# A change to a kernel

A Trainium2 kernel in raw Bass. Each change is traced through the code before it is run; then its result is given, and at the end why.

## The inputs

From the reference program:

~~~python
kernel_name = 'mk_conv_preact_d1_conv_nchw256_f8da57'
_drawn_inputs = setup_inputs
def setup_inputs(seed: int = 0):
    np.random.seed(seed)
    _w = jnp.asarray
    def _rec_inputs():
        import jax
        import jax.numpy as jnp
        _gk = jax.random.key(seed)
        x = 7.22e-05 + 1 * jax.random.normal(jax.random.fold_in(_gk, 1), (8, 256, 64, 64), jnp.float32)
        return x
    x = _rec_inputs()
    def _L0_conv_setup():
        import jax, jax.numpy as jnp
        import numpy as np
        H = 8
        DK = 64
        L = 64
        BN_EPS = 1e-05
        def calc_reindexing_tensor(l, Lr):
            x = jnp.arange(l)[:, None, None]
            i = jnp.arange(l)[None, :, None]
            r = jnp.arange(-(Lr - 1), Lr)[None, None, :]
            return ((i - x == r) & (jnp.abs(i - x) <= Lr)).astype(jnp.float32)
        key = jax.random.key(seed)
        ks = jax.random.split(key, 6)
        b, c, x, y = (8, 256, 64, 64)
        dim_hidden = H * DK
        return {'img': jax.random.normal(ks[0], (b, c, x, y), jnp.float32), 'w_qkv': jax.random.normal(ks[1], (dim_hidden * 3, c), jnp.float32) * 0.02, 'w_out': jax.random.normal(ks[2], (c, dim_hidden), jnp.float32) * 0.02, 'b_out': jnp.zeros((c,), jnp.float32), 'rel_rows': jax.random.normal(ks[3], (2 * L - 1, DK), jnp.float32), 'rel_columns': jax.random.normal(ks[4], (2 * L - 1, DK), jnp.float32), 'bn_gamma': jnp.ones((DK,), jnp.float32), 'bn_beta': jnp.zeros((DK,), jnp.float32)}
    _L0_conv_all = _L0_conv_setup()
    _L0_conv_in = {k: v for k, v in _L0_conv_all.items() if k in ('w_qkv', 'w_out', 'b_out', 'rel_rows', 'rel_columns', 'bn_gamma', 'bn_beta', )}
    del _L0_conv_all
    return {
        "x": x,
        "L0_conv_w_qkv": _L0_conv_in["w_qkv"],
        "L0_conv_w_out": _L0_conv_in["w_out"],
        "L0_conv_b_out": _L0_conv_in["b_out"],
        "L0_conv_rel_rows": _L0_conv_in["rel_rows"],
        "L0_conv_rel_columns": _L0_conv_in["rel_columns"],
        "L0_conv_bn_gamma": _L0_conv_in["bn_gamma"],
        "L0_conv_bn_beta": _L0_conv_in["bn_beta"],
    }
def setup_inputs(seed=0):
    import zlib
    import numpy as np
    out = dict(_drawn_inputs(seed))
    spreads = {'L0_conv_b_out': (0.0, 0.8), 'L0_conv_bn_gamma': (1.0, 0.2), 'L0_conv_bn_beta': (0.0, 0.1)}
    factors = {}
    for name, (base, spread) in spreads.items():
        noise = np.random.default_rng([zlib.crc32(name.encode()), seed]).standard_normal(out[name].shape)
        drawn = base * np.exp(spread * noise) if base else spread * noise
        out[name] = jnp.asarray(drawn.astype(out[name].dtype))
    for name, factor in factors.items():
        out[name] = (out[name] * factor).astype(out[name].dtype)
    return out
~~~

## The kernel

This version passes the check below. Parts that the changes do not touch are left out, as marked.

~~~python
from contextlib import ExitStack
import concourse.bass as bass
from concourse import mybir
F32 = mybir.dt.float32
F16 = mybir.dt.float16
ALU = mybir.AluOpType
ACT = mybir.ActivationFunctionType
AX = mybir.AxisListType
P = 128
GN_EPS = 1e-5
BN_EPS = 1e-5
TINY = 1e-30
BANKS = 5
BANK = 512
YST = 2
YSQ = 2
def attention_kernel(nc, x, w_qkv_t, w_out_t, b_out, rel_rows_t, rel_cols_t, gamma, beta,
                     ident_in, group_in, parity_in, out):
    NB, C, H, W = x.shape
    CC = C // P
    DK = rel_rows_t.shape[0]
    HID = w_out_t.shape[0]
    HP = HID // P
    PIX = H * W
    HALF = W // 2
    NT = NB * HP
    NREL = 2 * W - 1
# ... lines 28 to 30 left out
    N_BN = float(NB * (HID // DK) * PIX)
    q_dram = nc.dram_tensor("q_scratch", (NT, 2, DK, 2, 2, H * HALF), F16, kind="Internal").ap()
    y_dram = nc.dram_tensor("y_scratch", (NT, 2, HALF, 2, H, DK), F32, kind="Internal").ap()
    c_dram = nc.dram_tensor("ctx_scratch", (NT, P, DK), F32, kind="Internal").ap()
    TERMS = ((0, 0), (0, 1), (1, 0))
    KV, Q, SX, YH = 2 * 8, 8, 8, 8
    fills = []
    for hp in range(HP):
        if hp == 0:
            fills += [("kv", 0, i) for i in range(KV)]
        if hp > 0:
            fills += [("yh", hp - 1, i) for i in range(YH)]
        fills += [("q", hp, i) for i in range(Q)]
        fills += [("sx", hp, i) for i in range(SX)]
        if hp + 1 < HP:
            fills += [("kv", hp + 1, i) for i in range(KV)]
    fills += [("yh", HP - 1, i) for i in range(YH)]
    NF = len(fills)
    assert NF % BANKS == 0
    pos = {f: n for n, f in enumerate(fills)}
    after_kv = {hp: pos["kv", hp, KV - 1] for hp in range(HP)}
    with ExitStack() as top:
        def sb(name, shape, dt, c=top):
            return c.enter_context(nc.sbuf_tensor(name, list(shape), dt))
        def ps(name, shape, c=top):
            return c.enter_context(nc.psum_tensor(name, list(shape), F32))
        def sem(name, c=top):
            return c.enter_context(nc.semaphore(name))
        bank = ps("bank", [P, BANKS, BANK])
        ctx_ps = ps("ctx_ps", [P, BANK])
# ... lines 61 to 91 left out
            def _(sp):
                sp.dma_start(w_f[:, :, :], w_qkv_t.rearrange("(a p) n -> p a n", p=P)).then_inc(s_ld, 16)
                sp.dma_start(wo_f[:, :, :], w_out_t.rearrange("(a p) n -> p a n", p=P)).then_inc(s_ld, 16)
                sp.dma_start(ident[:, :], ident_in[:, :]).then_inc(s_ld, 16)
                sp.dma_start(group[:, :], group_in[:, :]).then_inc(s_ld, 16)
                sp.dma_start(parity[:, :], parity_in[:, :]).then_inc(s_ld, 16)
                for g in range(2):
                    sp.dma_start(rel_in[g * 64:g * 64 + 64, 0, :], rel_rows_t[:, :]).then_inc(s_ld, 16)
                    sp.dma_start(rel_in[g * 64:g * 64 + 64, 1, :], rel_cols_t[:, :]).then_inc(s_ld, 16)
                sp.wait_ge(s_ld, 144)
            @block.gpsimd
            def _(pool):
                pool.wait_ge(s_mx, 4)
                pool.partition_all_reduce(scale_all[:, :], mx[:, :], P, bass.bass_isa.ReduceOp.max).then_inc(s_all, 1)
                pool.memset(minus_half[:, :], -0.5).then_inc(s_all, 1)
# ... lines 107 to 142 left out
        with p1, nc.Block() as block:
# ... lines 144 to 146 left out
            k_f = sb("k_f", [P, HALF, P], F32, p1)
            p_hi = sb("p_hi", [P, HALF, P], F16, p1)
            p_lo = sb("p_lo", [P, HALF, P], F16, p1)
            VW = P + 2
            v_hi = sb("v_hi", [P, 2, HALF, VW], F16, p1)
            v_lo = sb("v_lo", [P, 2, HALF, VW], F16, p1)
# ... lines 153 to 156 left out
            yst = sb("yst", [P, YST, BANK], F32, p1)
# ... lines 158 to 161 left out
            negmax = sb("negmax", [P, P], F32, p1)
            colmax = sb("colmax", [P, 1], F32, p1)
            cden = sb("cden", [P, 1], F32, p1)
            cst = sb("cst", [P, DK], F32, p1)
# ... lines 166 to 171 left out
            filled = sem("filled", p1)
            hi_done = sem("hi_done", p1)
            freed = sem("freed", p1)
# ... lines 175 to 180 left out
            x_lo_a = sem("x_lo_a", p1)
            x_lo_b = sem("x_lo_b", p1)
            kmax_done = sem("kmax_done", p1)
            small = sem("small", p1)
            max_done = sem("max_done", p1)
            shifted = sem("shifted", p1)
            exp_done = sem("exp_done", p1)
            p_hi_done = sem("p_hi_done", p1)
            p_lo_done = sem("p_lo_done", p1)
            ctx_done = sem("ctx_done", p1)
            ctx_out = sem("ctx_out", p1)
            ctx_st = sem("ctx_st", p1)
# ... lines 193 to 196 left out
            NXC = 4
            XC = PIX // NXC
            NBN = 16 + 1 + 2 + 2 + 1 + 4 + 2
            def evacuated(b, key):
                return b * NF + (BANKS + 1 + pos[key])
            xh_kv = [t[:, :, :].rearrange("p c (k y) -> p c y k", y=HALF) for t in (x_hi, x_lo)]
            xh_q = [t[:, :, :].rearrange("p c (x g y) -> p c g x y", g=2, y=HALF) for t in (x_hi, x_lo)]
            w_kv = [t[:, :, HID:3 * HID].rearrange("p c (t n) -> p c t n", t=2) for t in (w_hi, w_lo)]
            @block.sync
            def _(sp):
                def load_x(index):
                    for c in range(CC):
                        sp.dma_start(x_f[:, c, :], x_chunks[index, c]).then_inc(x_in, 16)
                sp.sem_inc(q_st, 64)
                sp.sem_inc(ctx_st, 16)
                for s in range(YST):
                    sp.sem_inc(y_st[s], 32)
                load_x(0)
                with sp.Fori(0, NB) as b:
                    sp.wait_ge(x_lo_a, (b + 1) * NXC)
                    sp.wait_ge(x_lo_b, (b + 1) * NXC)
                    load_x((b + 1) % NB)
                    for hp in range(HP):
                        t = b * HP + hp
                        sp.wait_ge(freed, evacuated(b, ("q", hp, Q - 1)))
                        for part, src in enumerate((q_hi, q_lo)):
                            for g in range(2):
                                sp.dma_start(q_dram[t].rearrange("h d l g n -> l g d h n")[part, g],
                                             src[g * 64:g * 64 + 64, :, :, :].rearrange("p h x y -> p h (x y)")
                                             ).then_inc(q_st, 16)
                        for i in range(YH):
                            sp.wait_ge(freed, evacuated(b, ("yh", hp, i)))
                            for g in range(2):
                                sp.dma_start(
                                    y_dram[t, g, 4 * i:4 * i + 4].rearrange("y h x e -> x (y h) e"),
                                    yst[g * 64:g * 64 + 64, i % YST, :].rearrange("p (y e) -> p y e", e=DK)
                                    ).then_inc(y_st[i % YST], 16)
                        sp.wait_ge(ctx_out, t * 3 + 4)
                        sp.dma_start(c_dram[t], cst[:, :]).then_inc(ctx_st, 16)
                sp.wait_ge(q_st, 64 * (NT + 1))
                sp.wait_ge(ctx_st, 16 * (NT + 1))
                for s in range(YST):
                    sp.wait_ge(y_st[s], 32 * (NT * YH // YST + 1))
                sp.wait_ge(x_in, 16 * CC * (NB + 1))
            @block.tensor
            def _(pe):
# ... lines 243 to 247 left out
                def gn_groups(nth):
                    pe.wait_ge(bn_done, nth * NBN + 21)
                    pe.matmul(gn_ps[:, 0:4], group[:, :], mv[:, :, :].rearrange("p c k -> p (c k)"),
                              start=True, stop=True).then_inc(gn_sum, 1)
                pe.sem_inc(ctx_done, 1)
                gn_groups(0)
                with pe.Fori(0, NB) as b:
                    for n, (kind, hp, i) in enumerate(fills):
                        t = b * HP + hp
                        r = n % BANKS
                        pe.wait_ge(freed, b * NF + (n + 1))
                        if kind == "kv":
                            if hp == 0 and i == 0:
                                pe.wait_ge(x_lo_a, (b + 1) * NXC)
                                pe.wait_ge(x_lo_b, (b + 1) * NXC)
                            for j in range(2):
                                y2 = 2 * i + j
                                for c in range(CC):
                                    mm = pairs(bank[:, r, j * 256:j * 256 + 256],
                                               [s[:, c, y2] for s in xh_kv],
                                               [s[:, c, :, hp * P:hp * P + P] for s in w_kv],
                                               c == 0, c == CC - 1)
                        elif kind == "q":
                            x0, h2 = (i // 2) * 16, i % 2
# ... lines 272 to 286 left out
                        else:
                            if i == 0:
                                pe.wait_ge(freed, evacuated(b, ("sx", hp, SX - 1)))
                            for j in range(4):
                                y2 = 4 * i + j
                                for h2 in range(2):
                                    mm = pairs(bank[:, r, (2 * j + h2) * 64:(2 * j + h2) * 64 + 64],
                                               [s[:, h2 * HALF + y2, :, :].rearrange("p g x -> p (g x)") for s in (sx_hi, sx_lo)],
                                               [s[:, hp % 2, y2, h2 * 64:h2 * 64 + 64] for s in (v_hi, v_lo)],
                                               True, True)
                        mm.then_inc(filled, 1)
                        for h in range(HP):
                            if n == after_kv[h] + 2:
                                pe.wait_ge(kmax_done, (b * HP + h) * 3 + 3)
                                pe.transpose(small_ps[:, 0:P], kmax[:, :], ident[:, :]).then_inc(small, 1)
                            if n == after_kv[h] + 5:
                                pe.wait_ge(max_done, (b * HP + h) * 3 + 2)
                                pe.matmul(small_ps[:, P:2 * P], ones[:, :], diag[:, :],
                                          start=True, stop=True).then_inc(small, 1)
                        if (kind, i) == ("yh", YH - 1):
                            pe.wait_ge(p_lo_done, t * 4 + 5)
                            pe.wait_ge(ctx_out, t * 3 + 1)
                            for y2 in range(HALF):
                                for k, (a, m) in enumerate(TERMS):
                                    mm = pe.matmul(ctx_ps[:, 0:VW], (p_hi, p_lo)[a][:, y2, :],
                                                   (v_hi, v_lo)[m][:, hp % 2, y2, :],
                                                   start=(y2 == 0 and k == 0), stop=(y2 == HALF - 1 and k == 2))
                            mm.then_inc(ctx_done, 1)
                        if (kind, hp, i) == ("q", 2, 5):
                            gn_groups(b + 1)
            @block.scalar
            def _(act):
                def split_x(nth, c, piece):
                    act.wait_ge(x_norm, nth * 8 + c * NXC + piece + 1)
                    s = slice(piece * XC, piece * XC + XC)
                    act.activation(x_hi[:, c, s], x_f[:, c, s], ACT.Copy).then_inc(x_hi_done, 1)
                for m in range(8):
                    split_x(0, m // NXC, m % NXC)
                act.wait_ge(init, 4)
                with act.Fori(0, NB) as b:
                    for n, (kind, hp, i) in enumerate(fills):
                        t = b * HP + hp
                        src = bank[:, n % BANKS, :]
                        if kind == "kv" and i == 0:
                            act.wait_ge(p_lo_done, t * 4 + 1)
                        if kind == "q" and i == 0:
                            act.wait_ge(q_st, t * 64 + 64)
                        if kind == "yh":
                            act.wait_ge(sums, (t * YH + i) * 2 + 4)
                        act.wait_ge(filled, b * NF + (n + 1))
                        if kind == "kv":
                            v = src.rearrange("p (j t n) -> p j t n", j=2, t=2)
                            act.activation(k_f[:, 2 * i:2 * i + 2, :], v[:, :, 0, :], ACT.Copy)
                            act.activation(v_hi[:, hp % 2, 2 * i:2 * i + 2, 0:P], v[:, :, 1, :],
                                           ACT.Copy).then_inc(hi_done, 1)
                        elif kind == "q":
                            x0, h2 = (i // 2) * 16, i % 2
                            act.activation(q_hi[:, h2, x0:x0 + 16, :].rearrange("p x y -> p (x y)"), src,
                                           ACT.Copy).then_inc(hi_done, 1)
                        elif kind == "sx":
                            for g in range(2):
                                o = act.activation(sx_hi[:, :, g, 8 * i:8 * i + 8],
                                                   src.rearrange("p (x h) -> p h x", x=8),
                                                   ACT.Copy, scale=parity[:, g:g + 1])
                            o.then_inc(hi_done, 1)
                        else:
                            act.activation(ysq[:, i % YSQ, :], src, ACT.Square).then_inc(hi_done, 1)
                        for h in range(HP):
                            j = n - after_kv[h] - 8
                            if 0 <= j < 4:
                                c = (b * HP + h) * 4 + (j + 1)
                                act.wait_ge(shifted, c)
                                kk = k_f[:, 8 * j:8 * j + 8, :]
                                act.activation(kk, kk, ACT.Exp, scale=scale_all[:, 0:1]).then_inc(exp_done, 1)
                            j = n - after_kv[h] - 10
                            if 0 <= j < 4:
                                c = (b * HP + h) * 4 + (j + 1)
                                act.wait_ge(exp_done, c)
                                act.wait_ge(ctx_done, b * HP + (h + 1))
                                act.activation(p_hi[:, 8 * j:8 * j + 8, :], k_f[:, 8 * j:8 * j + 8, :],
                                               ACT.Copy).then_inc(p_hi_done, 1)
                        if kind in ("sx", "yh") and hp == HP - 1:
                            m = n - pos["sx", HP - 1, 0]
                            if m < 8:
                                split_x(b + 1, m // NXC, m % NXC)
            def context_out(dve, t):
                dve.wait_ge(ctx_done, t + 2)
                dve.wait_ge(ctx_st, t * 16 + 16)
                dve.reciprocal(cden[:, :], ctx_ps[:, P:P + 1]).then_inc(ctx_out, 1)
                dve.wait_ge(ctx_out, t * 3 + 2)
                for g in range(2):
                    s = slice(g * 64, g * 64 + 64)
                    dve.tensor_scalar(cst[s, :], ctx_ps[s, g * 64:g * 64 + 64], cden[s, 0:1], factors[s, 0:1],
                                      ALU.mult, ALU.mult).then_inc(ctx_out, 1)
            @block.vector
            def _(dve):
# ... lines 383 to 389 left out
                def gn_stats(nth, k):
                    c, j = k // 8, k % 8
                    if k % 8 == 0:
                        dve.wait_ge(x_in, nth * 16 * CC + 16 * CC)
                    dve.bn_stats(bn6[:, c, j, :], x_f[:, c, j * 512:j * 512 + 512]).then_inc(bn_done, 1)
                def gn_channels(nth):
                    base = nth * NBN
                    dve.wait_ge(bn_done, base + 16)
                    dve.memset(spare[:, 0:2], 0.0).then_inc(bn_done, 1)
                    for c in range(CC):
                        dve.bn_aggr(mv[:, c, :], bn6[:, c, :, :].rearrange("p a b -> p (a b)")).then_inc(bn_done, 1)
                    dve.wait_ge(bn_done, base + 19)
                    for c in range(CC):
                        dve.scalar_tensor_tensor(mv[:, c, 1:2], mv[:, c, 0:1], mv[:, c, 0:1], mv[:, c, 1:2],
                                                 ALU.mult, ALU.add).then_inc(bn_done, 1)
                def gn_scale(nth):
                    base = nth * NBN + 21
                    dve.wait_ge(gn_sum, nth + 1)
                    dve.tensor_copy(gs[:, :, :].rearrange("p c k -> p (c k)"), gn_ps[:, 0:4]).then_inc(bn_done, 1)
                    dve.wait_ge(bn_done, base + 1)
                    dve.tensor_tensor(rstd[:, :], gs[:, :, 0], gs[:, :, 0], ALU.mult).then_inc(bn_done, 1)
                    dve.wait_ge(bn_done, base + 2)
                    dve.tensor_tensor(rstd[:, :], gs[:, :, 1], rstd[:, :], ALU.subtract).then_inc(bn_done, 1)
                    dve.wait_ge(bn_done, base + 3)
                    dve.tensor_scalar(rstd[:, :], rstd[:, :], 0.0, None, ALU.max).then_inc(bn_done, 1)
                    dve.wait_ge(bn_done, base + 4)
                    dve.tensor_scalar(rstd[:, :], rstd[:, :], GN_EPS, None, ALU.add).then_inc(bn_done, 1)
                def gn_bias(nth):
                    base = nth * NBN + 21
                    dve.wait_ge(gn_root, nth + 1)
                    dve.tensor_tensor(nbias[:, :], gs[:, :, 0], rstd[:, :], ALU.mult).then_inc(bn_done, 1)
                    dve.wait_ge(bn_done, base + 6)
                    dve.tensor_scalar(nbias[:, :], nbias[:, :], -1.0, None, ALU.mult).then_inc(bn_done, 1)
                def gn_apply(nth, k):
                    c, j = k // NXC, k % NXC
                    if k == 0:
                        dve.wait_ge(bn_done, nth * NBN + NBN)
                    s = x_f[:, c, j * XC:j * XC + XC]
                    dve.tensor_scalar(s, s, rstd[:, c:c + 1], nbias[:, c:c + 1],
                                      ALU.mult, ALU.add).then_inc(x_norm, 1)
                def split_x(nth, j):
                    dve.wait_ge(x_hi_done, nth * 8 + (j + 1))
                    s = slice(j * XC, j * XC + XC)
                    dve.tensor_tensor(x_lo[:, 0, s], x_f[:, 0, s], x_hi[:, 0, s], ALU.subtract).then_inc(x_lo_a, 1)
# ... lines 434 to 439 left out
                    gn_apply(0, k)
                for j in range(NXC):
                    split_x(0, j)
                with dve.Fori(0, NB) as b:
                    for n, (kind, hp, i) in enumerate(fills):
                        t = b * HP + hp
                        src = bank[:, n % BANKS, :]
                        if kind == "yh":
                            dve.wait_ge(y_st[i % YST], (t * (YH // YST) + (i // YST + 1)) * 32)
                            dve.wait_ge(sums, (t * YH + i) * 2 + 4)
                        dve.wait_ge(hi_done, b * NF + (n + 1))
                        if kind == "kv":
                            v = src.rearrange("p (j t n) -> p j t n", j=2, t=2)
                            dve.tensor_tensor(v_lo[:, hp % 2, 2 * i:2 * i + 2, 0:P], v[:, :, 1, :],
                                              v_hi[:, hp % 2, 2 * i:2 * i + 2, 0:P], ALU.subtract).then_inc(freed, 1)
                            if i % 8 == 7:
                                j = i // 8
                                dve.tensor_reduce(kmax_halves[:, j, :],
                                                  k_f[:, 16 * j:16 * j + 16, :].rearrange("p y c -> p c y"),
                                                  AX.X, ALU.max).then_inc(kmax_done, 1)
                            if i == KV - 1:
                                dve.wait_ge(kmax_done, t * 3 + 2)
                                dve.tensor_reduce(kmax[:, :], kmax_halves[:, :, :].rearrange("p y c -> p c y"),
                                                  AX.X, ALU.max).then_inc(kmax_done, 1)
                            if hp == 2:
                                gn_stats(b + 1, i)
                            if hp == 3 and i < 8:
                                gn_apply(b + 1, i)
                        elif kind == "q":
                            x0, h2 = (i // 2) * 16, i % 2
                            dve.tensor_tensor(q_lo[:, h2, x0:x0 + 16, :].rearrange("p x y -> p (x y)"), src,
                                              q_hi[:, h2, x0:x0 + 16, :].rearrange("p x y -> p (x y)"),
                                              ALU.subtract).then_inc(freed, 1)
                            if (hp, i) == (2, 3):
                                gn_channels(b + 1)
                            if (hp, i) == (2, 7):
                                gn_scale(b + 1)
                        elif kind == "sx":
                            if (hp, i) == (2, 4):
                                gn_bias(b + 1)
                            for g in range(2):
                                s = slice(8 * i, 8 * i + 8)
                                o = dve.scalar_tensor_tensor(sx_lo[:, :, g, s],
                                                             src.rearrange("p (x h) -> p h x", x=8),
                                                             parity[:, g:g + 1], sx_hi[:, :, g, s],
                                                             ALU.mult, ALU.subtract)
                            o.then_inc(freed, 1)
                        else:
                            dve.tensor_copy(yst[:, i % YST, :], src).then_inc(freed, 1)
                        for h in range(HP):
                            th = b * HP + h
                            if n == after_kv[h] + 3:
                                dve.wait_ge(small, th * 2 + 1)
                                dve.tensor_reduce(colmax[:, :], small_ps[:, 0:P], AX.X, ALU.max,
                                                  negate=True).then_inc(max_done, 1)
                                dve.wait_ge(max_done, th * 3 + 1)
                                dve.tensor_scalar(diag[:, :], ident[:, :], colmax[:, 0:1], None,
                                                  ALU.mult).then_inc(max_done, 1)
                            if n == after_kv[h] + 6:
                                dve.wait_ge(small, th * 2 + 2)
                                dve.tensor_copy(negmax[:, :], small_ps[:, P:2 * P]).then_inc(max_done, 1)
                            j = n - after_kv[h] - 11
                            if 0 <= j < 4:
                                dve.wait_ge(p_hi_done, th * 4 + (j + 1))
                                s = slice(8 * j, 8 * j + 8)
                                dve.tensor_tensor(p_lo[:, s, :], k_f[:, s, :], p_hi[:, s, :],
                                                  ALU.subtract).then_inc(p_lo_done, 1)
                        if (kind, i) == ("q", 4) and hp > 0:
                            context_out(dve, b * HP + (hp - 1))
                        if (kind, hp) in (("sx", HP - 1), ("yh", HP - 1)):
                            m = n - pos["sx", HP - 1, 0] - 1
                            if 0 <= m < NXC:
                                split_x(b + 1, m)
                    context_out(dve, b * HP + (HP - 1))
            @block.gpsimd
            def _(pool):
                def split_x(nth, j):
                    pool.wait_ge(x_hi_done, nth * 8 + (NXC + j + 1))
                    s = slice(j * XC, j * XC + XC)
                    pool.tensor_tensor(x_lo[:, 1, s], x_f[:, 1, s], x_hi[:, 1, s], ALU.subtract).then_inc(x_lo_b, 1)
                def gn_power(nth):
                    pool.wait_ge(bn_done, nth * NBN + 26)
                    pool.tensor_tensor(rstd[:, :], rstd[:, :], minus_half[:, 0:CC], ALU.pow).then_inc(gn_root, 1)
                def shift(t, j):
                    if j == 0:
                        pool.wait_ge(max_done, t * 3 + 3)
                    kk = k_f[:, 8 * j:8 * j + 8, :]
                    pool.tensor_tensor(kk, kk, negmax[:, :].unsqueeze(1).to_broadcast([P, 8, P]),
                                       ALU.add).then_inc(shifted, 1)
                def take_sums(b, hp, i):
                    u = (b * HP + hp) * YH + i
                    pool.wait_ge(freed, evacuated(b, ("yh", hp, i)))
                    pool.wait_ge(sums, u * 2 + 5)
                    pool.tensor_tensor(acc[:, 0, :], acc[:, 0, :], yst[:, i % YST, :], ALU.add).then_inc(sums, 1)
                    pool.wait_ge(sums, u * 2 + 6)
                    pool.tensor_tensor(acc[:, 1, :], acc[:, 1, :], ysq[:, i % YSQ, :], ALU.add).then_inc(sums, 1)
                pool.memset(acc[:, :, :], 0.0).then_inc(sums, 6)
                gn_power(0)
                for j in range(NXC):
                    split_x(0, j)
                with pool.Fori(0, NB) as b:
                    for hp in range(HP):
                        if hp > 0:
                            for i in range(YH - 2):
                                take_sums(b, hp - 1, i)
                        for j in range(4):
                            shift(b * HP + hp, j)
                        if hp > 0:
                            for i in range(YH - 2, YH):
                                take_sums(b, hp - 1, i)
                        if hp == 2:
                            gn_power(b + 1)
                    for j in range(NXC):
                        split_x(b + 1, j)
                    for i in range(YH):
                        take_sums(b, HP - 1, i)
        SY, RO, PR = 8, 8, CC * 8
        fills2 = [("sy", 0, i) for i in range(SY)]
        for hp in range(HP):
# ... lines 559 to 566 left out
        YC = 4
        XY = H // YC
        XS = 4
        with ExitStack() as p2, nc.Block() as block:
# ... lines 571 to 611 left out
            NSTAT = 12
            def done2(b, key):
                return b * NF2 + (NF2 + BANKS + 1 + pos2[key])
# ... lines 615 to 828 left out
def kernel(x, L0_conv_w_qkv, L0_conv_w_out, L0_conv_b_out, L0_conv_rel_rows, L0_conv_rel_columns,
# ... lines 830 to 847 left out
    args = [nc.dram_tensor(n, a.shape, mybir.dt.from_np(a.dtype), kind="ExternalInput").ap()
            for n, a in arrays.items()]
    out = nc.dram_tensor("out", arrays["x"].shape, F32, kind="ExternalOutput").ap()
# ... lines 851 to 854 left out
~~~

## The check

Each version is built for the chip and then run in the instruction-level simulator with its race detector on. The run must end, and the outputs must be finite and agree with the reference within bounds. A version can fail by a data race, a semaphore race, a deadlock, NaN or inf, wrong values, a read of memory that it has not written, or a refusal by the build. The simulator fills memory that was never written with NaN and refuses most reads of bytes that still belong to an earlier tile.

## Change 1, to the kernel above

~~~diff
--- before.py
+++ after.py
@@ -33,22 +33,32 @@
     y_dram = nc.dram_tensor("y_scratch", (NT, 2, HALF, 2, H, DK), F32, kind="Internal").ap()
     c_dram = nc.dram_tensor("ctx_scratch", (NT, P, DK), F32, kind="Internal").ap()
     TERMS = ((0, 0), (0, 1), (1, 0))
-    KV, Q, SX, YH = 2 * 8, 8, 8, 8
-    fills = []
-    for hp in range(HP):
-        if hp == 0:
-            fills += [("kv", 0, i) for i in range(KV)]
-        if hp > 0:
-            fills += [("yh", hp - 1, i) for i in range(YH)]
-        fills += [("q", hp, i) for i in range(Q)]
-        fills += [("sx", hp, i) for i in range(SX)]
-        if hp + 1 < HP:
-            fills += [("kv", hp + 1, i) for i in range(KV)]
-    fills += [("yh", HP - 1, i) for i in range(YH)]
-    NF = len(fills)
+    KV, Q, SX, YH = 16, 8, 8, 8
+    def turn_of(first):
+        order = [("kv", 0, i) for i in range(KV)] if first else []
+        for hp in range(HP):
+            for i in range(Q):
+                order.append(("q", hp, i))
+                if not (first and hp == 0):
+                    order.append(("yh", hp - 1, i))
+            if hp == HP - 1 or (first and hp == 0):
+                order += [("sx", hp, i) for i in range(SX)] + [("kv", hp + 1, i) for i in range(KV)]
+            else:
+                for i in range(SX):
+                    order += [("sx", hp, i), ("kv", hp + 1, i)]
+                order += [("kv", hp + 1, i) for i in range(SX, KV)]
+        return order
+    first_turn, loop_turn = turn_of(True), turn_of(False)
+    last_turn = [("yh", -1, i) for i in range(YH)]
+    NF = len(loop_turn)
+    SHIFT = len(first_turn) - NF
     assert NF % BANKS == 0
-    pos = {f: n for n, f in enumerate(fills)}
-    after_kv = {hp: pos["kv", hp, KV - 1] for hp in range(HP)}
+    def at(b, key):
+        if isinstance(b, int) and b == 0:
+            return first_turn.index(key)
+        kind, hp, i = key
+        n = loop_turn.index((kind, hp, i)) if hp >= 0 or kind == "yh" else loop_turn.index((kind, HP + hp, i)) - NF
+        return b * NF + (SHIFT + n)
     with ExitStack() as top:
         def sb(name, shape, dt, c=top):
             return c.enter_context(nc.sbuf_tensor(name, list(shape), dt))
@@ -198,7 +208,17 @@
             XC = PIX // NXC
             NBN = 16 + 1 + 2 + 2 + 1 + 4 + 2
             def evacuated(b, key):
-                return b * NF + (BANKS + 1 + pos[key])
+                return at(b, key) + (BANKS + 1)
+            def bank_of(order, n):
+                return (n if order is first_turn else n + SHIFT) % BANKS
+            def chain(order, n):
+                start = [(h, n - order.index(("q", h, 0))) for h in range(HP) if order is not last_turn]
+                return [(h, j) for h, j in start if 0 <= j < 16]
+            def turns(eng, turn):
+                turn(0, first_turn)
+                with eng.Fori(1, NB) as b:
+                    turn(b, loop_turn)
+                turn(NB, last_turn)
             xh_kv = [t[:, :, :].rearrange("p c (k y) -> p c y k", y=HALF) for t in (x_hi, x_lo)]
             xh_q = [t[:, :, :].rearrange("p c (x g y) -> p c g x y", g=2, y=HALF) for t in (x_hi, x_lo)]
             w_kv = [t[:, :, HID:3 * HID].rearrange("p c (t n) -> p c t n", t=2) for t in (w_hi, w_lo)]
@@ -212,27 +232,41 @@
                 for s in range(YST):
                     sp.sem_inc(y_st[s], 32)
                 load_x(0)
-                with sp.Fori(0, NB) as b:
+                def store_y(b, hp, i):
+                    sp.wait_ge(freed, evacuated(b, ("yh", hp, i)))
+                    for g in range(2):
+                        sp.dma_start(y_dram[b * HP + hp, g, 4 * i:4 * i + 4].rearrange("y h x e -> x (y h) e"),
+                                     yst[g * 64:g * 64 + 64, i % YST, :].rearrange("p (y e) -> p y e", e=DK)
+                                     ).then_inc(y_st[i % YST], 16)
+                def store_context(t):
+                    sp.wait_ge(ctx_out, t * 3 + 4)
+                    sp.dma_start(c_dram[t], cst[:, :]).then_inc(ctx_st, 16)
+                def turn(b, order):
+                    if order is last_turn:
+                        for i in range(YH):
+                            store_y(b, -1, i)
+                        store_context(b * HP - 1)
+                        return
                     sp.wait_ge(x_lo_a, (b + 1) * NXC)
                     sp.wait_ge(x_lo_b, (b + 1) * NXC)
                     load_x((b + 1) % NB)
                     for hp in range(HP):
-                        t = b * HP + hp
+                        before = order is loop_turn or hp > 0
+                        if before:
+                            for i in range(4):
+                                store_y(b, hp - 1, i)
+                            store_context(b * HP + (hp - 1))
+                            for i in range(4, YH - 1):
+                                store_y(b, hp - 1, i)
                         sp.wait_ge(freed, evacuated(b, ("q", hp, Q - 1)))
                         for part, src in enumerate((q_hi, q_lo)):
                             for g in range(2):
-                                sp.dma_start(q_dram[t].rearrange("h d l g n -> l g d h n")[part, g],
+                                sp.dma_start(q_dram[b * HP + hp].rearrange("h d l g n -> l g d h n")[part, g],
                                              src[g * 64:g * 64 + 64, :, :, :].rearrange("p h x y -> p h (x y)")
                                              ).then_inc(q_st, 16)
-                        for i in range(YH):
-                            sp.wait_ge(freed, evacuated(b, ("yh", hp, i)))
-                            for g in range(2):
-                                sp.dma_start(
-                                    y_dram[t, g, 4 * i:4 * i + 4].rearrange("y h x e -> x (y h) e"),
-                                    yst[g * 64:g * 64 + 64, i % YST, :].rearrange("p (y e) -> p y e", e=DK)
-                                    ).then_inc(y_st[i % YST], 16)
-                        sp.wait_ge(ctx_out, t * 3 + 4)
-                        sp.dma_start(c_dram[t], cst[:, :]).then_inc(ctx_st, 16)
+                        if before:
+                            store_y(b, hp - 1, YH - 1)
+                turns(sp, turn)
                 sp.wait_ge(q_st, 64 * (NT + 1))
                 sp.wait_ge(ctx_st, 16 * (NT + 1))
                 for s in range(YST):
@@ -251,21 +285,34 @@
                               start=True, stop=True).then_inc(gn_sum, 1)
                 pe.sem_inc(ctx_done, 1)
                 gn_groups(0)
-                with pe.Fori(0, NB) as b:
-                    for n, (kind, hp, i) in enumerate(fills):
-                        t = b * HP + hp
-                        r = n % BANKS
-                        pe.wait_ge(freed, b * NF + (n + 1))
+                def context_piece(b, hp, piece):
+                    t = b * HP + hp
+                    if piece == 0:
+                        pe.wait_ge(p_lo_done, t * 4 + 5)
+                        pe.wait_ge(ctx_out, t * 3 + 1)
+                    for y2 in range(4 * piece, 4 * piece + 4):
+                        for k, (a, m) in enumerate(TERMS):
+                            mm = pe.matmul(ctx_ps[:, 0:VW], (p_hi, p_lo)[a][:, y2, :],
+                                           (v_hi, v_lo)[m][:, hp % 2, y2, :],
+                                           start=(y2 == 0 and k == 0), stop=(y2 == HALF - 1 and k == 2))
+                    if piece == 7:
+                        mm.then_inc(ctx_done, 1)
+                def turn(b, order):
+                    for n, (kind, hp, i) in enumerate(order):
+                        N = at(b, (kind, hp, i))
+                        r = bank_of(order, n)
+                        pe.wait_ge(freed, N + 1)
                         if kind == "kv":
-                            if hp == 0 and i == 0:
-                                pe.wait_ge(x_lo_a, (b + 1) * NXC)
-                                pe.wait_ge(x_lo_b, (b + 1) * NXC)
+                            if hp % HP == 0 and i == 0:
+                                image = b + hp // HP
+                                pe.wait_ge(x_lo_a, (image + 1) * NXC)
+                                pe.wait_ge(x_lo_b, (image + 1) * NXC)
                             for j in range(2):
-                                y2 = 2 * i + j
+                                y2, c0 = 2 * i + j, (hp % HP) * P
                                 for c in range(CC):
                                     mm = pairs(bank[:, r, j * 256:j * 256 + 256],
                                                [s[:, c, y2] for s in xh_kv],
-                                               [s[:, c, :, hp * P:hp * P + P] for s in w_kv],
+                                               [s[:, c, :, c0:c0 + P] for s in w_kv],
                                                c == 0, c == CC - 1)
                         elif kind == "q":
                             x0, h2 = (i // 2) * 16, i % 2
@@ -295,25 +342,22 @@
                                                [s[:, hp % 2, y2, h2 * 64:h2 * 64 + 64] for s in (v_hi, v_lo)],
                                                True, True)
                         mm.then_inc(filled, 1)
-                        for h in range(HP):
-                            if n == after_kv[h] + 2:
-                                pe.wait_ge(kmax_done, (b * HP + h) * 3 + 3)
+                        for h, j in chain(order, n):
+                            t = b * HP + h
+                            if j < 8 and not (order is first_turn and h == 0):
+                                context_piece(b, h - 1, j)
+                            if j == 1:
+                                pe.wait_ge(kmax_done, t * 3 + 3)
                                 pe.transpose(small_ps[:, 0:P], kmax[:, :], ident[:, :]).then_inc(small, 1)
-                            if n == after_kv[h] + 5:
-                                pe.wait_ge(max_done, (b * HP + h) * 3 + 2)
+                            if j == 4:
+                                pe.wait_ge(max_done, t * 3 + 2)
                                 pe.matmul(small_ps[:, P:2 * P], ones[:, :], diag[:, :],
                                           start=True, stop=True).then_inc(small, 1)
-                        if (kind, i) == ("yh", YH - 1):
-                            pe.wait_ge(p_lo_done, t * 4 + 5)
-                            pe.wait_ge(ctx_out, t * 3 + 1)
-                            for y2 in range(HALF):
-                                for k, (a, m) in enumerate(TERMS):
-                                    mm = pe.matmul(ctx_ps[:, 0:VW], (p_hi, p_lo)[a][:, y2, :],
-                                                   (v_hi, v_lo)[m][:, hp % 2, y2, :],
-                                                   start=(y2 == 0 and k == 0), stop=(y2 == HALF - 1 and k == 2))
-                            mm.then_inc(ctx_done, 1)
-                        if (kind, hp, i) == ("q", 2, 5):
-                            gn_groups(b + 1)
+                            if (h, j) == (2, 4):
+                                gn_groups(b + 1)
+                        if order is last_turn:
+                            context_piece(b, -1, n)
+                turns(pe, turn)
             @block.scalar
             def _(act):
                 def split_x(nth, c, piece):
@@ -323,17 +367,18 @@
                 for m in range(8):
                     split_x(0, m // NXC, m % NXC)
                 act.wait_ge(init, 4)
-                with act.Fori(0, NB) as b:
-                    for n, (kind, hp, i) in enumerate(fills):
+                def turn(b, order):
+                    for n, (kind, hp, i) in enumerate(order):
                         t = b * HP + hp
-                        src = bank[:, n % BANKS, :]
-                        if kind == "kv" and i == 0:
+                        r = bank_of(order, n)
+                        src = bank[:, r, :]
+                        if kind == "kv" and i == 0 and not (order is first_turn and hp == 0):
                             act.wait_ge(p_lo_done, t * 4 + 1)
                         if kind == "q" and i == 0:
                             act.wait_ge(q_st, t * 64 + 64)
                         if kind == "yh":
                             act.wait_ge(sums, (t * YH + i) * 2 + 4)
-                        act.wait_ge(filled, b * NF + (n + 1))
+                        act.wait_ge(filled, at(b, (kind, hp, i)) + 1)
                         if kind == "kv":
                             v = src.rearrange("p (j t n) -> p j t n", j=2, t=2)
                             act.activation(k_f[:, 2 * i:2 * i + 2, :], v[:, :, 0, :], ACT.Copy)
@@ -351,24 +396,20 @@
                             o.then_inc(hi_done, 1)
                         else:
                             act.activation(ysq[:, i % YSQ, :], src, ACT.Square).then_inc(hi_done, 1)
-                        for h in range(HP):
-                            j = n - after_kv[h] - 8
-                            if 0 <= j < 4:
-                                c = (b * HP + h) * 4 + (j + 1)
-                                act.wait_ge(shifted, c)
-                                kk = k_f[:, 8 * j:8 * j + 8, :]
+                        for h, j in chain(order, n):
+                            c = (b * HP + h) * 4
+                            if 7 <= j < 11:
+                                act.wait_ge(shifted, c + (j - 6))
+                                kk = k_f[:, 8 * (j - 7):8 * (j - 7) + 8, :]
                                 act.activation(kk, kk, ACT.Exp, scale=scale_all[:, 0:1]).then_inc(exp_done, 1)
-                            j = n - after_kv[h] - 10
-                            if 0 <= j < 4:
-                                c = (b * HP + h) * 4 + (j + 1)
-                                act.wait_ge(exp_done, c)
+                            if 9 <= j < 13:
+                                act.wait_ge(exp_done, c + (j - 8))
                                 act.wait_ge(ctx_done, b * HP + (h + 1))
-                                act.activation(p_hi[:, 8 * j:8 * j + 8, :], k_f[:, 8 * j:8 * j + 8, :],
-                                               ACT.Copy).then_inc(p_hi_done, 1)
-                        if kind in ("sx", "yh") and hp == HP - 1:
-                            m = n - pos["sx", HP - 1, 0]
-                            if m < 8:
-                                split_x(b + 1, m // NXC, m % NXC)
+                                s = slice(8 * (j - 9), 8 * (j - 9) + 8)
+                                act.activation(p_hi[:, s, :], k_f[:, s, :], ACT.Copy).then_inc(p_hi_done, 1)
+                        if kind == "sx" and hp == HP - 1:
+                            split_x(b + 1, i // NXC, i % NXC)
+                turns(act, turn)
             def context_out(dve, t):
                 dve.wait_ge(ctx_done, t + 2)
                 dve.wait_ge(ctx_st, t * 16 + 16)
@@ -440,14 +481,14 @@
                     gn_apply(0, k)
                 for j in range(NXC):
                     split_x(0, j)
-                with dve.Fori(0, NB) as b:
-                    for n, (kind, hp, i) in enumerate(fills):
+                def turn(b, order):
+                    for n, (kind, hp, i) in enumerate(order):
                         t = b * HP + hp
-                        src = bank[:, n % BANKS, :]
+                        src = bank[:, bank_of(order, n), :]
                         if kind == "yh":
                             dve.wait_ge(y_st[i % YST], (t * (YH // YST) + (i // YST + 1)) * 32)
                             dve.wait_ge(sums, (t * YH + i) * 2 + 4)
-                        dve.wait_ge(hi_done, b * NF + (n + 1))
+                        dve.wait_ge(hi_done, at(b, (kind, hp, i)) + 1)
                         if kind == "kv":
                             v = src.rearrange("p (j t n) -> p j t n", j=2, t=2)
                             dve.tensor_tensor(v_lo[:, hp % 2, 2 * i:2 * i + 2, 0:P], v[:, :, 1, :],
@@ -461,22 +502,18 @@
                                 dve.wait_ge(kmax_done, t * 3 + 2)
                                 dve.tensor_reduce(kmax[:, :], kmax_halves[:, :, :].rearrange("p y c -> p c y"),
                                                   AX.X, ALU.max).then_inc(kmax_done, 1)
-                            if hp == 2:
-                                gn_stats(b + 1, i)
-                            if hp == 3 and i < 8:
-                                gn_apply(b + 1, i)
+                            if hp in (1, 2) and i >= 8:
+                                gn_stats(b + 1, (hp - 1) * 8 + (i - 8))
+                            if hp == 3 and i >= 8:
+                                if i == 8:
+                                    gn_bias(b + 1)
+                                gn_apply(b + 1, i - 8)
                         elif kind == "q":
                             x0, h2 = (i // 2) * 16, i % 2
                             dve.tensor_tensor(q_lo[:, h2, x0:x0 + 16, :].rearrange("p x y -> p (x y)"), src,
                                               q_hi[:, h2, x0:x0 + 16, :].rearrange("p x y -> p (x y)"),
                                               ALU.subtract).then_inc(freed, 1)
-                            if (hp, i) == (2, 3):
-                                gn_channels(b + 1)
-                            if (hp, i) == (2, 7):
-                                gn_scale(b + 1)
                         elif kind == "sx":
-                            if (hp, i) == (2, 4):
-                                gn_bias(b + 1)
                             for g in range(2):
                                 s = slice(8 * i, 8 * i + 8)
                                 o = dve.scalar_tensor_tensor(sx_lo[:, :, g, s],
@@ -486,31 +523,40 @@
                             o.then_inc(freed, 1)
                         else:
                             dve.tensor_copy(yst[:, i % YST, :], src).then_inc(freed, 1)
-                        for h in range(HP):
+                        for h, j in chain(order, n):
                             th = b * HP + h
-                            if n == after_kv[h] + 3:
+                            if j == 2:
                                 dve.wait_ge(small, th * 2 + 1)
                                 dve.tensor_reduce(colmax[:, :], small_ps[:, 0:P], AX.X, ALU.max,
                                                   negate=True).then_inc(max_done, 1)
                                 dve.wait_ge(max_done, th * 3 + 1)
                                 dve.tensor_scalar(diag[:, :], ident[:, :], colmax[:, 0:1], None,
                                                   ALU.mult).then_inc(max_done, 1)
-                            if n == after_kv[h] + 6:
+                            if j == 5:
                                 dve.wait_ge(small, th * 2 + 2)
                                 dve.tensor_copy(negmax[:, :], small_ps[:, P:2 * P]).then_inc(max_done, 1)
-                            j = n - after_kv[h] - 11
-                            if 0 <= j < 4:
-                                dve.wait_ge(p_hi_done, th * 4 + (j + 1))
-                                s = slice(8 * j, 8 * j + 8)
+                            if 6 <= j < 10:
+                                if j == 6:
+                                    dve.wait_ge(max_done, th * 3 + 3)
+                                kk = k_f[:, 8 * (j - 6):8 * (j - 6) + 8, :]
+                                dve.tensor_tensor(kk, kk, negmax[:, :].unsqueeze(1).to_broadcast([P, 8, P]),
+                                                  ALU.add).then_inc(shifted, 1)
+                            if j == 9 and not (order is first_turn and h == 0):
+                                context_out(dve, b * HP + (h - 1))
+                            if 11 <= j < 15:
+                                dve.wait_ge(p_hi_done, th * 4 + (j - 10))
+                                s = slice(8 * (j - 11), 8 * (j - 11) + 8)
                                 dve.tensor_tensor(p_lo[:, s, :], k_f[:, s, :], p_hi[:, s, :],
                                                   ALU.subtract).then_inc(p_lo_done, 1)
-                        if (kind, i) == ("q", 4) and hp > 0:
-                            context_out(dve, b * HP + (hp - 1))
-                        if (kind, hp) in (("sx", HP - 1), ("yh", HP - 1)):
-                            m = n - pos["sx", HP - 1, 0] - 1
-                            if 0 <= m < NXC:
-                                split_x(b + 1, m)
-                    context_out(dve, b * HP + (HP - 1))
+                            if (h, j) == (2, 1):
+                                gn_channels(b + 1)
+                            if (h, j) == (2, 8):
+                                gn_scale(b + 1)
+                        if kind == "sx" and hp == HP - 1 and 1 <= i <= NXC:
+                            split_x(b + 1, i - 1)
+                    if order is last_turn:
+                        context_out(dve, b * HP - 1)
+                turns(dve, turn)
             @block.gpsimd
             def _(pool):
                 def split_x(nth, j):
@@ -520,12 +566,6 @@
                 def gn_power(nth):
                     pool.wait_ge(bn_done, nth * NBN + 26)
                     pool.tensor_tensor(rstd[:, :], rstd[:, :], minus_half[:, 0:CC], ALU.pow).then_inc(gn_root, 1)
-                def shift(t, j):
-                    if j == 0:
-                        pool.wait_ge(max_done, t * 3 + 3)
-                    kk = k_f[:, 8 * j:8 * j + 8, :]
-                    pool.tensor_tensor(kk, kk, negmax[:, :].unsqueeze(1).to_broadcast([P, 8, P]),
-                                       ALU.add).then_inc(shifted, 1)
                 def take_sums(b, hp, i):
                     u = (b * HP + hp) * YH + i
                     pool.wait_ge(freed, evacuated(b, ("yh", hp, i)))
@@ -537,22 +577,15 @@
                 gn_power(0)
                 for j in range(NXC):
                     split_x(0, j)
-                with pool.Fori(0, NB) as b:
-                    for hp in range(HP):
-                        if hp > 0:
-                            for i in range(YH - 2):
-                                take_sums(b, hp - 1, i)
-                        for j in range(4):
-                            shift(b * HP + hp, j)
-                        if hp > 0:
-                            for i in range(YH - 2, YH):
-                                take_sums(b, hp - 1, i)
-                        if hp == 2:
+                def turn(b, order):
+                    for kind, hp, i in order:
+                        if kind == "yh":
+                            take_sums(b, hp, i)
+                        if (kind, hp, i) == ("yh", 1, YH - 1):
                             gn_power(b + 1)
-                    for j in range(NXC):
-                        split_x(b + 1, j)
-                    for i in range(YH):
-                        take_sums(b, HP - 1, i)
+                        if kind == "sx" and hp == HP - 1 and i >= NXC:
+                            split_x(b + 1, i - NXC)
+                turns(pool, turn)
         SY, RO, PR = 8, 8, CC * 8
         fills2 = [("sy", 0, i) for i in range(SY)]
         for hp in range(HP):
~~~

### Trace

1. Hunks in order.
- `fills` and `pos` give way to `turn_of`, `first_turn`, `loop_turn`, `last_turn`, `NF`, `SHIFT` and `at`.
- `evacuated` becomes `at(b, key) + (BANKS + 1)`; `bank_of`, `chain` and `turns` are new.
- SP: `store_y`, `store_context` and a `turn`, touching `yst`, `cst`, `q_st`, `y_st`, `ctx_st`.
- PE: `context_piece` spreads the `ctx_ps` accumulation over eight fills; waits become `N + 1`; the `small_ps` and `gn_ps` work moves to `chain`.
- ACT: waits on `filled` use `at`; exp and `p_hi` move to j 7 to 12.
- DVE: waits on `hi_done` use `at`; the shift of `k_f` comes here from Pool; the gn steps and `split_x` move.
- Pool: `shift` goes; `take_sums` follows the order list.

2. Sizes. HID is 512, so HP = 4, and NB = 8. A loop turn has 4 × (8 q + 8 yh + 8 sx + 16 kv) = 160 fills. The first turn has 16 + 32 + 3 × 40 = 168, so SHIFT = 8. `assert NF % BANKS == 0` holds, 160 = 32 × 5. The last turn has eight. Global positions are therefore 0 to 167, then 160b + 8 + n for b = 1 to 7, then 1288 to 1295.

3. Does `at` give those positions in the first and loop turns? At b = 0 the Python int takes `first_turn.index(key)`. In the loop `b` is the loop variable, and `b * NF + (SHIFT + n)` gives 168 at b = 1, n = 0. For yh with hp = -1, the key `("sx", -1, 7)` uses index 143 - 160, giving 160 + 8 - 17 = 151 at b = 1; in the first turn sx 3 starts at 16 + 32 + 80 + 16 = 144, so its index 7 is 151. They agree.

4. Do banks agree? `bank_of` uses n, or n + 8, modulo 5, and every b * 160 is a multiple of five. The last turn starts at 1288, and 1288 mod 5 = 3 = 8 mod 5. Banks rotate consistently.

5. Is the moved shift ordered? DVE copies `negmax` at j = 5, waits `max_done` th*3+3 at j = 6, and increments `shifted`. ACT waits `shifted` c + 1 at j = 7. Earlier `k_f` reductions are covered by the `kmax_done` wait, PE transpose and `small` chain. The Pool wait that went with `shift` reappears as this `max_done` wait.

6. Is `ctx_ps` safe when cut into pieces? Piece 0 waits `p_lo_done` t*4+5 and `ctx_out` t*3+1; the start flag is only on the first matmul and the stop flag on the last, at piece 7. Other fills write `bank`, a different tensor. `context_out` at j = 9 waits `ctx_done` t + 2, after piece 7 at j = 7. `p_hi` of h waits `ctx_done` t + 1, hence after the pieces reading the old `p_hi`. `v` slot (h-1) % 2 is rewritten by kv h+1 only after the 16-fill q/yh span.

7. Does the SP order block yst? SP stores yh 0 to 3, the context, yh 4 to 6, q, then yh 7. DVE's yh 5 needs the store of yh 3, which precedes the context; DVE's `context_out` comes after yh 4 at j = 9, which needs only yh 2 stored. yh 6 needs yh 4 stored, after the context. yh 7 needs yh 5, stored before the q wait, and q 7 precedes yh 7. No cycle here.

8. The group-norm moves. `gn_stats` k 0 to 7 run in kv 1 and 8 to 15 in kv 2; `gn_channels` follows at (2, 1), `gn_groups` on PE at (2, 4), `gn_scale` at (2, 8), `gn_power` after yh 1's last fill, and `gn_bias` at kv 3, i = 8. The count 16 + 1 + 2 + 2 + 5 + 2 = 28 equals NBN, whose bases stay in order. The sharing of `gn_ps` with other PSUM tensors is in left-out lines; no claim rests on it.

9. The image change. ACT splits `x_hi` at sx 3, i = 0 to 7, DVE `x_lo` half at i = 1 to 4, Pool at i = 4 to 7. PE's `("kv", 4, 0)` waits `x_lo_a` and `x_lo_b` at (image + 1) * 4 with image = b + 1. DVE at i = 1 + j needs only `x_hi_done` j + 1, already issued by ACT. This closes.

10. Does `at` also fit the last turn? The key is `("yh", -1, i)` and b = 8, so the first branch is not taken. `kind == "yh"` sends it to `loop_turn.index(("yh", -1, i))`. In `loop_turn`, q and yh alternate: q0 0, yh 0 at 1, q1 at 2, yh 1 at 3. The index is 2i + 1, while `last_turn` holds the eight yh fills back to back, at index i. So `at` yields 1280 + 8 + 2i + 1 = 1289 + 2i, against the true 1288 + i.

11. What do the waits ask for? Before the last turn `filled` and `hi_done` are at most 1288. `freed` reaches 1293, since a fill n needs n + 1 and an evacuation gives n + 6, so it begins at five.
- PE i = 0 asks `freed` 1290 and i = 1 asks 1292; both pass, and `filled` reaches 1290.
- PE i = 2 asks `freed` 1294, which needs DVE to finish its i = 0.
- DVE i = 0 asks `hi_done` at(…) + 1 = 1290, which needs ACT's i = 0 and i = 1.
- ACT i = 0 asks `filled` 1290 and passes, so `hi_done` is 1289. ACT i = 1 asks `filled` 1292, which needs PE's i = 2 and i = 3.

12. PE i = 2 waits on DVE i = 0, DVE i = 0 on ACT i = 1, ACT i = 1 on PE i = 2: a closed cycle. No other line increments these semaphores in that stretch. Independently, Pool's `take_sums` and SP's `store_y` at i = 7 ask `freed` 1289 + 14 + 6 = 1309, while eight evacuations can bring it only to 1301.

13. Can that over-waiting produce a race first? The last-turn counts are too high, so each wait is stricter; nothing reads early there.

14. Weighing. The first and loop turns trace clean on the printed lines. The last turn's position formula is wrong, and its cycle is met on every schedule. The forecast is that instructions stop for ever in the closing turn, after image 7's loop turn.

Verdict before the run: it deadlocks (chance of passing: 3 in 100).

### Result

The version deadlocked.

~~~text
DeadlockException: Deadlock detected!
simulate(): machine quiescent with 42 timeline(s) still parked — deadlock:
  core 0 I-11785: parked on SemWait { wait: SyncWait { sync_type: semaphore, id: 106, ant_name: Some("hi_done"), wait_mode: sem_ge_imm, wait_value: Some(1290), wait_reg: None }, receive_overhead_ns: 7 }
  core 0 I-12487: parked on SemWait { wait: SyncWait { sync_type: semaphore, id: 107, ant_name: Some("freed"), wait_mode: sem_ge_imm, wait_value: Some(1295), wait_reg: None }, receive_overhead_ns: 8 }
  core 0 I-7805: parked on SemWait { wait: SyncWait { sync_type: semaphore, id: 107, ant_name: Some("freed"), wait_mode: sem_ge_imm, wait_value: Some(1294), wait_reg: None }, receive_overhead_ns: 29 }
~~~

## Trying a fix

Step 10 found this fault and steps 11 and 12 its cycle. Of the three waits printed from 42, `freed` 1294 is PE's at i = 2, `hi_done` 1290 DVE's at i = 0, and `freed` 1295 fits Pool's or SP's `evacuated` at i = 0.

~~~diff
--- before.py
+++ after.py
@@ -58,4 +58,6 @@
             return first_turn.index(key)
         kind, hp, i = key
+        if isinstance(b, int) and b == NB and kind == "yh":
+            return b * NF + (SHIFT + last_turn.index(key))
         n = loop_turn.index((kind, hp, i)) if hp >= 0 or kind == "yh" else loop_turn.index((kind, HP + hp, i)) - NF
         return b * NF + (SHIFT + n)
~~~

Positions become 1288 + i, so PE asks `freed` 1289 + i, ACT and DVE ask 1289 + i, and `evacuated` ends at 1301, which eight evacuations reach. PE's `("sx", -1, 7)` key keeps the old branch and its 1271. `context_out` asks `ctx_done` 33, which 1 + 32 supplies. The remaining risk is a race or wrong value in the closing turn or the second phase, which the deadlock hid. Chance of passing: 87 in 100.

The patched version passed the check.

The run confirms that the closing turn ends with outputs that agree; a chip run was not made. The patch cures the fault: the counts become those the eight fills produce, and no wait or order is added, nor any overlap given up. Steps 5 to 9 get the simulator's support only as a whole, since no hunk ran alone.

## Why change 1 failed

The deciding rule comes from the code: a wait must ask for a count that its producers can reach without first passing that wait. In the earlier kernel `pos` and the fill loops of PE, ACT and DVE came from one list, `fills`, so a position could not differ from the order in which the fills ran; SP and Pool took their `freed` counts from the same `pos`. A chip would hang too; the Trainium skill's page "Debugging Trainium Hangs" names unsatisfiable semaphore waits as a usual cause.

The trace in hindsight. Steps 10 to 12 decided it. False is step 13, "so each wait is stricter": PE's `evacuated(b, ("sx", hp, SX - 1))` in the last turn gives 1271 + 6 = 1277, the exact count, and the `sums` and `y_st` waits do not use `at`. Its conclusion is unaffected. Step 11's start of `freed` at five is inferred from the printed waits, as the increment is left out. Step 12's further excess, 1309 against 1301, is gone in the patched version, whose pass supports steps 5 to 9 in the simulator only.

To carry over. When one loop is split into a first, a repeated and a last turn, evaluate the position formula in each turn against that turn's own order. Check that every wait built on it covers the producer it needs, and asks for a count that can be reached before that wait passes.
